# A change to a kernel

A Trainium2 kernel in raw Bass. Each change is traced through the code before it is run; then its result is given, and at the end why.

## The inputs

From the reference program:

~~~python
kernel_name = 'mk_vit_tower_postln_d1_tok_img256_r4_991035'
~~~

The reference program's inputs, by name, type and shape:

~~~text
x: float32 [16, 3, 128, 128]
L0_tok_conv_w: float32 [64, 3, 16, 16]
L0_tok_conv_b: float32 [64]
L0_tok_ln_w: float32 [64]
L0_tok_ln_b: float32 [64]
L0_tok_qkv_w: float32 [192, 64]
L0_tok_qkv_b: float32 [192]
L0_tok_proj_w: float32 [64, 64]
L0_tok_proj_b: float32 [64]
L0_tok_ff_w1: float32 [256, 64]
L0_tok_ff_b1: float32 [256]
L0_tok_ff_w2: float32 [64, 256]
L0_tok_ff_b2: float32 [64]
L0_attn_Wq: float32 [64, 64]
L0_attn_bq: float32 [64]
L0_attn_Wk: float32 [64, 64]
L0_attn_bk: float32 [64]
L0_attn_Wv: float32 [64, 64]
L0_attn_bv: float32 [64]
L0_attn_beta: float32 [2]
L0_ffn_ln1_w: float32 [64]
L0_ffn_ln2_w: float32 [64]
L0_ffn_wq: float32 [64, 64]
L0_ffn_wk: float32 [32, 64]
L0_ffn_wv: float32 [32, 64]
L0_ffn_wo: float32 [64, 64]
L0_ffn_router_w: float32 [8, 64]
L0_ffn_w1: float32 [8, 170, 64]
L0_ffn_w2: float32 [8, 64, 170]
L0_ffn_w3: float32 [8, 170, 64]
~~~

## The kernel

This version passes the check below. Parts that the changes do not touch are left out, as marked.

~~~python
import math
from contextlib import ExitStack
import concourse.bass as bass
from concourse import mybir
ALU = mybir.AluOpType
ACT = mybir.ActivationFunctionType
AX = mybir.AxisListType.X
F32 = mybir.dt.float32
F32R = mybir.dt.float32r
BF16 = mybir.dt.bfloat16
P = 128
B, C, IMG, PATCH = 16, 3, 128, 16
GRID = IMG // PATCH
N = GRID * GRID
D = 64
HALF = 64
COLS = B * N * D // P
HC = COLS // 2
KCH = C * PATCH * PATCH // P
W8 = B // 2
HEADS, HD = 8, 8
# ... lines 22 to 33 stand in the diff
XW = 2 * COLS + D
PACK_A = dict(ident=P, conv_b=1, centring=P, pos=N, ln_w=1, ln_b=1, ln2=1)
PACK_B = dict(ff1=FF, ff1_b=2, ff2=2 * D, ff2_b=1, wq=P, wk=P, wv=P, proj=P, bq=1, bk=1, bv=1, bp=1,
# ... lines 37 to 43 stand in the diff
    return sum(pack.values())
def columns(pack, name):
    at = 0
# ... lines 47 to 51 left out
def build(nc, x, pack_a, pack_b, pack_c, pack_d, pack_e, out):
    with ExitStack() as ctx:
        def sb(name, shape, dt=F32):
            return ctx.enter_context(nc.sbuf_tensor(name, shape, dt))
        made = {}
        def sem(name):
            if name not in made:
                made[name] = ctx.enter_context(nc.semaphore(name))
            return made[name]
        idle_bf = sb("idle_bf", [P, 512], BF16)
        PS = ctx.enter_context(nc.psum_tensor("PS", [P, 8, 512], F32))
# ... lines 63 to 66 left out
        up_hi = sb("up_hi", [P, 2 * CH * P], F32R)
        up_lo = sb("up_lo", [P, 2 * CH * P], F32R)
        down_w = sb("down_w", [P, DOWN_AT[CH]])
        def a(name):
            return A[:, columns(PACK_A, name)]
        def b(name):
            return Bp[:, columns(PACK_B, name)]
        def c(name):
            return Cp[:, columns(PACK_C, name)]
        shared_x = sb("shared_x", [P, KCH * XW])
        shared_p = sb("shared_p", [P, 4 * COLS])
# ... lines 78 to 83 left out
        squares = sb("squares", [P, COLS])
        normed = sb("normed", [P, COLS])
        sq_sums = sb("sq_sums", [P, 8])
        std = sb("std", [P, 8])
# ... lines 88 to 94 stand in the diff
        pos_b = sb("pos_b", [P, N])
        proj_bias = sb("proj_bias", [P, 1])
        h0 = sb("h0", [P, COLS])
# ... lines 98 to 103 left out
        vo = sb("vo", [P, 2, W8, 4, 2, HD + 1])
        r1 = sb("r1", [P, W8, HEADS])
# ... lines 106 to 109 left out
        bias = sb("bias", [P, N])
        q2_bias = sb("q2_bias", [P, 1])
        q2 = qf
        k2 = sb("k2", [P, COLS])
        v2 = sb("v2", [P, W8, D + 1])
        s2 = sb("s2", [P, COLS])
        on = s2[:, :].rearrange("q (w d) -> q w d", d=D)
        s2_top = sb("s2_top", [P, W8])
        s2_shift = sb("s2_shift", [P, COLS])
# ... lines 119 to 128 left out
        vo3 = sb("vo3", [P, 2, W8, FKV, 2, FHD + 1])
        k3_heads = shared_x[:, 0:W8 * 2 * N].rearrange("q (w h n) -> q w h n", w=W8, h=2)
        causal_bf = sb("causal_bf", [P, 8 * N], BF16)
        ident_bf = sb("ident_bf", [P, P], BF16)
        attended3 = attended
        h5 = f1
        h45 = attended
        h5n = normed
        parts = sb("parts", [P, W8, 2, N])
        xf = sb("xf", [P, 2, COLS], F32R)
        router_s = sb("router_s", [P, NE])
        router_parts = sb("router_parts", [P, 2, NE], F32R)
        gate = shared_f[:, 0:UPBUF * COLS].rearrange("q (k c) -> q k c", k=UPBUF)
        hh = shared_h[:, 0:CH * 2 * COLS].rearrange("q (c s t) -> q c s t", c=CH, s=2)
        small = {k: sb("r_" + k, [P, 8, NE]) for k in
                 ("low", "logits", "shift", "exp", "prob", "same1", "rank1", "one1", "prob2", "same2", "rank2", "one2",
# ... lines 145 to 154 stand in the diff
            return consts[:, n:n + 1]
        def tiles(t):
            return t[:, :].rearrange("q (t d) -> q t d", d=D)
        def half(t, g):
            return t[:, g * HC:(g + 1) * HC]
        def vo_part(h2, p, g):
            return vo[HALF * h2:HALF * h2 + HALF, p, 4 * g:4 * g + 4, :, h2, 0:HD]
        def vo3_part(h2, p, g):
# ... lines 163 to 179 stand in the diff
            for k in range(KCH):
                sp.dma_start(x_sb[:, k, :], x[k]).then_inc(sem(f"x_loaded{k}"), 16)
            sp.dma_start(A[:, :], pack_a).then_inc(sem("pack_a_loaded"), 16)
            sp.dma_start(Bp[:, :], pack_b).then_inc(sem("pack_b_loaded"), 16)
# ... lines 184 to 194 stand in the diff
            ident = a("ident")
            def stay_awake(n, bank, cols=512):
                for _ in range(n):
                    mm(PS[:, bank, 0:cols], idle_bf[:, 0:P], idle_bf[:, 0:cols], start=True, stop=True)
            def conv_products(k):
                pe.wait_ge(sem(f"x_loaded{k}"), 16)
                for g in range(2):
                    for s in range(2):
                        first = s * COLS + g * HC
# ... lines 204 to 224 left out
            def values(src, w, wide, bank, g):
                for u in (2 * g, 2 * g + 1):
                    at = (u % 2) * 2 * wide
# ... lines 228 to 255 left out
            for g in range(2):
                pe.wait_ge(sem("f1_ready"), g + 1)
                cols = slice(g * HC, (g + 1) * HC)
# ... lines 259 to 280 left out
            def mix1(w):
# ... lines 282 to 286 left out
                for s in range(2):
                    r = slice(HALF * s, HALF * s + HALF)
                    for ch in range(4):
                        at = ((w % 4) * 4 + ch) * wide
# ... lines 291 to 293 left out
            def mixed_to_features(name, bank, g):
                pe.wait_ge(sem(name + "_divided"), g + 1)
                for w in range(4 * g, 4 * g + 4):
                    for s in range(2):
                        r = slice(HALF * s, HALF * s + HALF)
                        t = mm(PS[r, bank, (w % 4) * N:(w % 4 + 1) * N], on[r, w, :], ident[r, r], start=True, stop=True)
                t.then_inc(sem(name + "_back"), 1)
            def project1(g):
# ... lines 302 to 308 stand in the diff
                    stay_awake(2, 1)
                if w >= 1:
                    turn1(w - 1)
# ... lines 312 to 330 left out
            pe.wait_ge(sem("pack_c_loaded"), 16)
            for g in range(2):
                pe.wait_ge(sem("h3_ready"), g + 1)
# ... lines 334 to 340 stand in the diff
                   start=True, stop=True, skip_group_check=True)
                pe.wait_ge(sem("k2_dve"), g + 1)
                for w in range(4 * g, 4 * g + 4):
# ... lines 344 to 358 left out
            for g in range(2):
                pe.wait_ge(sem("v2_ready"), g + 1)
                pe.wait_ge(sem("att2_probs"), g + 1)
                for u in (2 * g, 2 * g + 1):
                    for s in range(2):
                        for p in range(2):
                            r = slice(HALF * p, HALF * p + HALF)
                            at = ((u % 2) * 2 + s) * (D + 1)
# ... lines 367 to 375 left out
            for g in range(2):
                pe.wait_ge(sem("h4f_ready"), g + 1)
                cols = slice(g * HC, (g + 1) * HC)
# ... lines 379 to 383 left out
            def scores3(g, hg):
# ... lines 385 to 391 left out
                for w in range(4 * g, 4 * g + 4):
                    for s in range(2):
                        rows = slice(HALF * s + 32 * hg, HALF * s + 32 * hg + 32)
# ... lines 395 to 405 left out
            def mix3(i):
                g, ch = i // 2, i % 2
# ... lines 408 to 411 left out
                for w in range(4 * g, 4 * g + 4):
                    for s in range(2):
                        r = slice(HALF * s, HALF * s + HALF)
                        at = ((w % 4) * FKV + ch) * wide
                        t = mm(PS[r, 3 + 4 * g, at:at + wide],
                               probs[:, i % 2, (w % 4) * P + s * HALF:(w % 4) * P + (s + 1) * HALF],
                               vo3[:, w % 2, (w // 2) * 2 + s, ch].rearrange("q e d -> q (e d)"), start=True, stop=True)
# ... lines 419 to 426 stand in the diff
                values(h4f, c("fv"), FKV * FHD, 3 + 4 * g, g).then_inc(sem("v3_mm"), 1)
            turn3(0)
            scores3(1, 0)
# ... lines 430 to 451 left out
            for g in range(2):
                pe.wait_ge(sem("parts_ready"), g + 1)
                for s in range(2):
                    for u in (2 * g, 2 * g + 1):
# ... lines 456 to 462 stand in the diff
                           router_parts[:, :, :].rearrange("q l e -> q (l e)"), start=True, stop=True)
# ... lines 464 to 512 stand in the diff
            def bring_table(func):
                f(table_use[:, :], const(1.0), func)
            def roots(name, dst, factor, eps):
                for g in range(2):
                    act.wait_ge(sem(name + "_sq_sum"), g + 1)
                    f(dst[:, 4 * g:4 * g + 4], sq_sums[:, 4 * g:4 * g + 4], ACT.Sqrt, scale=factor, bias=const(eps))\
                        .then_inc(sem(name + "_std"), 1)
            def squares_of(name, ready, count, src):
                for g in range(2):
                    act.wait_ge(sem(ready), count[g])
                    f(half(squares, g), half(src, g), ACT.Square).then_inc(sem(name + "_squared"), 1)
            def gelus(name, u_banks):
                for g in range(2):
                    act.wait_ge(sem(name + "_up"), g + 1)
                    for m in range(2):
                        f(hidden[:, m, :, g * HC:(g + 1) * HC],
                          PS[:, u_banks[g]:u_banks[g] + 2, m * HC:(m + 1) * HC],
                          ACT.Gelu_apprx_tanh, bias=b("ff1_b")[:, m:m + 1]).then_inc(sem(name + "_gelu"), 1)
            act.wait_ge(sem("consts_made"), 1)
# ... lines 532 to 534 left out
            f(half(emb, 0), PS[:, 4, 0:HC], ACT.Identity, bias=a("conv_b")).then_inc(sem("emb_ready0"), 1)
            for g in range(2):
                act.wait_ge(sem("emb_centred"), g + 1)
                f(half(squares, g), PS[:, CENTRED_BANKS[g], 0:HC], ACT.Square).then_inc(sem("ln0_squared"), 1)
# ... lines 539 to 542 left out
            for g in range(2):
                act.wait_ge(sem("ffn1_down"), g + 1)
                f(half(f1, g), PS[:, 6 + g, 0:HC], ACT.Identity, bias=b("ff2_b")).then_inc(sem("f1_ready"), 1)
            def queries1(g):
                act.wait_ge(sem("q1_mm"), g + 1)
                f(half(qf, g), PS[:, 2 * g, 0:HC], ACT.Identity, bias=b("bq")).then_inc(sem("q1_act"), 1)
            def last_heads1(g):
                act.wait_ge(sem("kf_ready"), g + 1)
                for h in range(5, 8):
                    t = f(k_heads[:, 4 * g:4 * g + 4, h, :], half(kf, g).rearrange("q (w n) -> q w n", n=N), ACT.Copy,
                          scale=b("head_mask")[:, h:h + 1])
                t.then_inc(sem("k1_act"), 1)
            def values1(g):
                act.wait_ge(sem("v1_mm"), g + 1)
                src = PS[HALF:P, 4 + g, 0:HC].rearrange("q (t c e d) -> q t c e d", t=4, c=4, e=2)
                for h2_ in range(2):
                    t = f(vo_part(h2_, 1, g), src[:, :, :, h2_, :], ACT.Copy)
# ... lines 560 to 566 stand in the diff
            between = [queries1, last_heads1, values1]
            for w in range(W8):
                act.wait_ge(sem("att1_turned"), w + 1)
                if w >= 2:
                    act.wait_ge(sem("att1_mixed"), w - 1)
                f(probs[:, w % 2, :], PS[:, w % 2, :], ACT.Exp, scale=scale1).then_inc(sem("att1_probs"), 1)
                if w < len(between):
                    between[w](1)
                if w + 1 in UP_STEPS:
                    cols = up_columns(w + 1)
                    f(up_hi[:, cols], up_w[:, cols], ACT.Copy, scale=a("ln2")).then_inc(sem("up_high_act"), 1)
            for g in range(2):
# ... lines 579 to 585 stand in the diff
                    .then_inc(sem("q2_act"), 1)
            for g in range(2):
                act.wait_ge(sem("att2_turned"), g + 1)
# ... lines 589 to 592 left out
            for g in range(2):
                at = slice(4 * g, 4 * g + 4)
# ... lines 595 to 598 left out
            for g in range(2):
                act.wait_ge(sem("h4_turned"), g + 1)
                f(half(h4f, g), PS[:, 4 * g, 0:HC], ACT.Copy, scale=c("ln1")).then_inc(sem("h4f_ready"), 1)
            bring_table(ACT.Exp)
            for g in range(2):
                act.wait_ge(sem("kr_ready"), g + 1)
                for h in range(2):
# ... lines 606 to 612 stand in the diff
                    for p in range(2):
                        src = PS[HALF * p:HALF * (p + 1), 3 + 4 * g, 0:P].rearrange(
                            "q (t c d) -> q t c d", t=4, c=FKV)
                        t = f(vo3_part(h2_, p, g), src, ACT.Copy)
                t.then_inc(sem("v3_ready"), 1)
            scale3 = float(FHD) ** -0.5
            for i in range(4):
# ... lines 620 to 622 left out
                f(probs[:, i % 2, :], PS[:, 2 + 4 * (i % 2), :], ACT.Exp, scale=scale3).then_inc(sem("att3_probs"), 1)
            bring_table(ACT.Sqrt)
            for g in range(2):
                act.wait_ge(sem("att3_back"), g + 1)
                f(half(attended3, g), PS[:, 2 + 4 * g, 0:HC], ACT.Copy).then_inc(sem("att3_ready"), 1)
            for g in range(2):
                act.wait_ge(sem("fo_mm"), g + 1)
                f(half(squares, g), PS[:, 4 * g, 0:HC], ACT.Square).then_inc(sem("rms2_squared"), 1)
# ... lines 631 to 636 left out
            for g in range(2):
                act.wait_ge(sem("parts_turned"), g + 1)
                f(half(xf[:, 1], g), PS[:, TURNED_BANKS[1][g], 0:HC], ACT.Copy).then_inc(sem("xf_ready1"), 1)
            for n in range(2 * CH):
                act.wait_ge(sem("up_mm"), 2 * n + 1)
                if n >= UPBUF:
# ... lines 643 to 652 stand in the diff
            g_.memset(idle_bf[:, :], 0.0).then_inc(sem("idle_made"), 1)
            for n, value in enumerate(CONSTS):
# ... lines 655 to 690 stand in the diff
            def block_sums(name, w, n):
                v.reduce_sum(means[:, 0:n], w.rearrange("q (n d) -> q n d", d=D), AX).then_inc(sem(name + "_sum"), 1)
            def less_means(name, w, n):
# ... lines 694 to 700 left out
            def sum_squares(name, g):
                ve.wait_ge(sem(name + "_squared"), g + 1)
                v.reduce_sum(sq_sums[:, 4 * g:4 * g + 4], tiles(squares)[:, 4 * g:4 * g + 4], AX)\
                    .then_inc(sem(name + "_sq_sum"), 1)
            def invert(name, g, dst, src):
                ts = slice(4 * g, 4 * g + 4)
                ve.wait_ge(sem(name + "_std"), g + 1)
                v.reciprocal(dst[:, ts], src[:, ts]).then_inc(sem(name + "_rstd"), 1)
            def scale(name, g, dst, src, by):
                ts = slice(4 * g, 4 * g + 4)
                ve.wait_ge(sem(name + "_rstd"), g + 1)
                return v.tensor_tensor(tiles(dst)[:, ts], tiles(src)[:, ts], by[:, ts].unsqueeze(2).to_broadcast([P, 4, D]),
                                       ALU.mult)
            ve.wait_ge(sem("pack_a_loaded"), 16)
            ve.wait_ge(sem("conv_summed"), 2)
            v.tensor_scalar(half(emb, 1), PS[:, 5, 0:HC], a("conv_b"), None, ALU.add).then_inc(sem("emb_ready1"), 1)
# ... lines 717 to 719 left out
            for g in range(2):
# ... lines 721 to 723 left out
                v.tensor_tensor(tiles(normed)[:, ts], PS[:, CENTRED_BANKS[g], 0:HC].rearrange("q (t d) -> q t d", d=D),
                                rstd[:, ts].unsqueeze(2).to_broadcast([P, 4, D]), ALU.mult).then_inc(sem("ln0_normed"), 1)
            ve.wait_ge(sem("pack_b_loaded"), 16)
            ve.wait_ge(sem("proj_bv"), 1)
            v.tensor_tensor(proj_bias[:, :], PS[:, 3, 0:1], b("bp"), ALU.add).then_inc(sem("proj_bias_made"), 1)
            ve.wait_ge(sem("pos_b_made"), 1)
            places = pos_b[:, :].unsqueeze(1).to_broadcast([P, W8 // 2, N])
            for g in range(2):
                ve.wait_ge(sem("emb_turned"), g + 1)
                v.scalar_tensor_tensor(out=half(h0, g).rearrange("q (w n) -> q w n", n=N),
                                       in0=PS[:, 4 + g, 0:HC].rearrange("q (w n) -> q w n", n=N), scalar=a("ln_w"), in1=places,
                                       op0=ALU.mult, op1=ALU.add).then_inc(sem("ffn1_in"), 1)
            ve.wait_ge(sem("up_w_loaded"), 16)
            v.tensor_scalar(up_hi[:, 0:UP_FIRST], up_w[:, 0:UP_FIRST], a("ln2"), None, ALU.mult).then_inc(sem("up_high_dve"), 1)
            def up_low(cols):
                v.scalar_tensor_tensor(out=up_lo[:, cols], in0=up_w[:, cols], scalar=a("ln2"), in1=up_hi[:, cols].bitcast(F32),
                                       op0=ALU.mult, op1=ALU.subtract).then_inc(sem("up_split"), 1)
# ... lines 741 to 743 left out
                centre("av", c("av"), 2).then_inc(sem("v2_centred"), 1)
                ve.wait_ge(sem("v2_centred"), 1)
                centre("abv", c("abv"), 1).then_inc(sem("v2_centred"), 1)
# ... lines 747 to 754 stand in the diff
                ve.wait_ge(sem("k1_mm"), g + 1)
                v.tensor_scalar(half(kf, g), PS[:, 2 * g + 1, 0:HC], b("bk"), None, ALU.add).then_inc(sem("kf_ready"), 1)
# ... lines 757 to 762 left out
            def values1(g):
                ve.wait_ge(sem("v1_mm"), g + 1)
                src = PS[0:HALF, 4 + g, 0:HC].rearrange("q (t c e d) -> q t c e d", t=4, c=4, e=2)
                for h2_ in range(2):
                    t = v.tensor_copy(vo_part(h2_, 0, g), src[:, :, :, h2_, :])
# ... lines 768 to 774 stand in the diff
                ve.wait_ge(sem(name + "_scores"), n + 1)
                if n >= 2:
                    ve.wait_ge(sem(name + "_turned"), n - 1)
                tops = top[:, n % 2, :].rearrange("q (b h) -> q b h", b=2)
                v.reduce_max(tops, rows, AX).then_inc(sem(name + "_top"), 1)
# ... lines 780 to 783 left out
            def divide(name, bank, g, heads, size):
# ... lines 785 to 787 left out
                v.reciprocal(rec, mix[:, :, :, size]).then_inc(sem(name + "_recip"), 1)
# ... lines 789 to 802 left out
                    ve.wait_ge(sem("pack_c_loaded"), 16)
# ... lines 804 to 816 left out
            centre("down", down_w[:, :], DOWN_AT[CH] // D).then_inc(sem("down_centred"), 1)
# ... lines 818 to 824 left out
            for g in range(2):
                ts = slice(4 * g, 4 * g + 4)
                rows = PS[:, 4 * g, 0:HC].rearrange("q (w n) -> q w n", n=N)
# ... lines 828 to 900 left out
                v.tensor_tensor(half(h45, g), PS[:, 4 * g, 0:HC], half(h4, g), ALU.add).then_inc(sem("h45_ready"), 1)
            def spread(name):
                return few[name][:, :].unsqueeze(2).to_broadcast([P, 8, NE])
            rank = c("rank").unsqueeze(1).to_broadcast([P, 8, NE])
            logit_parts = PS[:, 2, 0:16 * NE].rearrange("q (t l e) -> q t l e", l=2, e=NE)
            logits = small["logits"][:, :, :]
            routed = sem("router_step")
# ... lines 908 to 913 left out
            router_steps = [
# ... lines 915 to 937 left out
            def route(first, last):
                for n in range(first, last):
                    if n == 0:
                        ve.wait_ge(sem("router_exp"), 1)
                    else:
# ... lines 943 to 959 stand in the diff
                    v.tensor_tensor(small["shift"][:, :, :], logits, spread("top"), ALU.subtract).then_inc(sem("logits_read"), 1)
                if n == 9:
                    ve.wait_ge(sem("h45_ready"), 2)
                    ve.wait_ge(sem("down_centred"), 1)
                    block_sums("h45", h45[:, :], 8)
                if n == 13:
                    less_means("h45", h45[:, :], 8).then_inc(sem("h45_centred"), 1)
                if n >= ROUTE_FROM:
# ... lines 968 to 1011 stand in the diff
    def both(m):
        return np.concatenate([m, m], axis=0)
# ... lines 1014 to 1019 left out
    def col(vec):
        return both(vec.reshape(D, 1))
    def row(vec):
        return np.broadcast_to(vec.reshape(1, -1), (P, vec.size))
# ... lines 1024 to 1026 left out
        return np.ascontiguousarray(np.concatenate([parts[k] for k in names], axis=1))
# ... lines 1028 to 1033 left out
    pack_a = pack(PACK_A, dict(
        ident=np.eye(P, dtype=np.float32), conv_b=col(w("L0_tok_conv_b")),
        centring=np.kron(np.eye(2), np.eye(D) - 1.0 / D).astype(np.float32), pos=both(pe.T),
        ln_w=col(w("L0_tok_ln_w")), ln_b=col(w("L0_tok_ln_b")),
        ln2=col(w("L0_ffn_ln2_w"))))
# ... lines 1039 to 1058 left out
    causal = np.where(n[:, None] >= n[None, :], 0.0, -1e30).astype(np.float32)
    pack_c = pack(PACK_C, dict(
# ... lines 1061 to 1063 left out
        fq=diag(wq.reshape(D, D).T), fq_turned=diag(wq[:, turned].reshape(D, D).T),
        fk=diag(wk.reshape(D, D).T), fk_turned=diag(wk[:, turned].reshape(D, D).T),
        fv=diag(w("L0_ffn_wv").T), fo=diag(w("L0_ffn_wo").T), router=both(w("L0_ffn_router_w").T),
# ... lines 1067 to 1083 stand in the diff
    import numpy as np
    import concourse.bacc as bacc
    from concourse.bass_utils import run_bass_kernel_spmd
# ... lines 1087 to 1095 left out
~~~

## The check

Each version is built for the chip and then run in the instruction-level simulator with its race detector on. The run must end, and the outputs must be finite and agree with the reference within bounds. A version can fail by a data race, a semaphore race, a deadlock, NaN or inf, wrong values, a read of memory that it has not written, or a refusal by the build. The simulator fills memory that was never written with NaN and refuses most reads of bytes that still belong to an earlier tile.

## Change 1, to the kernel above

~~~diff
--- before.py
+++ after.py
@@ -22,12 +22,17 @@
 FF = 256
 FH, FHD, FKV = 4, 16, 2
 NE, HID = 8, 170
-CH = -(-NE * HID // P)
+REST = HID - P
+PER_REST = P // REST
+RESTS = -(-NE // PER_REST)
+CH = RESTS + NE
 UPBUF = 3
 UP_FIRST = 1408
 UP_STEPS = (3, 4, 5, 6)
 def experts_of(chunk):
-    return range(chunk * P // HID, min((chunk * P + P - 1) // HID, NE - 1) + 1)
+    if chunk < RESTS:
+        return range(chunk * PER_REST, min((chunk + 1) * PER_REST, NE))
+    return range(chunk - RESTS, chunk - RESTS + 1)
 DOWN_AT = [D * sum(len(experts_of(ch)) for ch in range(n)) for n in range(CH + 1)]
 EPS = 1e-5
 EPS_RMS = 1e-6
@@ -37,7 +42,7 @@
               head_mask=HEADS)
 PACK_C = dict(aq=P, ak=P, av=P, abq=1, abk=1, abv=D, beta=2, cosines=2 * N,
               fq=P, fq_turned=P, fk=P, fk_turned=P, fv=2 * FKV * FHD, fo=P, router=NE, rope_cos=N, rope_sin=N,
-              causal=2 * N, fhead_mask=FH // 2, rank=NE, ln1=1)
+              causal=2 * N, fhead_mask=FH // 2, rank=NE, ln1=1, pick=2 * NE)
 PACK_D = dict(up=2 * CH * P)
 PACK_E = dict(down=DOWN_AT[CH])
 def width(pack):
@@ -88,7 +93,6 @@
         rstd = sb("rstd", [P, 8])
         std_rms = sb("std_rms", [P, 8])
         rstd_rms = sb("rstd_rms", [P, 8])
-        spare = sb("spare", [P, 1])
         consts = sb("consts", [P, 4])
         euler = sb("euler", [P, 8, NE])
         table_use = sb("table_use", [P, 1])
@@ -145,10 +149,15 @@
                   "part1", "part2", "both", "weights")}
         few = {k: sb("r_" + k, [P, 8]) for k in
                ("top", "sum", "rsum", "first", "first_rank", "second", "second_rank", "total", "total_eps", "rtotal")}
-        weighted = shared_p[:, 2 * COLS:].rearrange("q (k e d) -> q k e d", k=2, e=NE)
-        mixed = s2[:, :].rearrange("q (u s d) -> q u s d", u=4, s=2)
-        h6 = s2_shift[:, :].rearrange("q (n d) -> q n d", d=D)
-        out_sb = k2[:, :].rearrange("q (n d) -> q n d", d=D)
+        route_parts = sb("route_parts", [P, 4, 2, 2 * NE])
+        route_rows = sb("route_rows", [4 * NE, COLS], F32R)
+        pick = sb("pick", [4 * NE, NE, P], F32R)
+        spread_w = shared_p[:, :].rearrange("q (k c) -> q k c", k=4)
+        product = shared_x[:, 0:NE * COLS].rearrange("q (e c) -> q e c", e=NE)
+        summed = s2
+        total6 = k2
+        h6 = s2_shift
+        out_sb = normed
         CONSTS = (1.0, EPS, EPS_RMS, EPS_RMS * EPS)
         def const(value):
             n = CONSTS.index(value)
@@ -163,17 +172,17 @@
             return vo3[HALF * h2:HALF * h2 + HALF, p, 4 * g:4 * g + 4, :, h2, 0:FHD]
         TURNED_BANKS = ((1, 6), (5, 2))
         UP_BANKS = (6, 3, 0)
-        DOWN_BANKS = (5, 2, 3, 4)
-        LAST_BANK = 6
-        ROUTE_FROM = 17
-        LAST_TILES = (4, 2, 2)
+        DOWN_BANKS = (5, 2, 3, 4, 0, 1, 5)
+        LAST_BANKS = (2, 3)
+        ROUTED_BANK = 7
+        SPREAD_BANKS = (6, 7)
+        FINAL_BANKS = (0, 1)
+        ROUTE_FROM = 14
         CENTRED_BANKS = (6, 1)
         def up_columns(w):
             wide = (2 * CH * P - UP_FIRST) // len(UP_STEPS)
             first = UP_FIRST + UP_STEPS.index(w) * wide
             return slice(first, first + wide)
-        def n_before(group):
-            return sum(LAST_TILES[:group])
         block = ctx.enter_context(nc.Block())
         @block.sync
         def _(sp):
@@ -184,11 +193,13 @@
             sp.dma_start(up_w[:, :], pack_d).then_inc(sem("up_w_loaded"), 16)
             sp.dma_start(Cp[:, :], pack_c).then_inc(sem("pack_c_loaded"), 16)
             sp.dma_start(down_w[:, :], pack_e).then_inc(sem("down_w_loaded"), 16)
-            for first, last, groups in ((0, 4, 1), (4, 8, 3)):
-                sp.wait_ge(sem("out_normed"), groups)
-                rows = out.rearrange("(t p) n d -> t (p n) d", p=2)[first:last].rearrange("t q d -> q t d")
-                sp.dma_start(rows, out_sb[:, first:last]).then_inc(sem("stored"), 16)
-            sp.wait_ge(sem("stored"), 32)
+            rows = out.rearrange("(s u p) n d -> s (p n) u d", s=2, p=2)
+            for g in range(2):
+                sp.wait_ge(sem("out_normed"), g + 1)
+                for s in range(2):
+                    sp.dma_start(rows[s][:, 2 * g:2 * g + 2], tiles(out_sb).rearrange("q (u s) d -> q u s d", s=2)[:, 2 * g:2 * g + 2, s])\
+                        .then_inc(sem("stored"), 16)
+            sp.wait_ge(sem("stored"), 64)
         @block.tensor
         def _(pe):
             mm, tp = nc.tensor.matmul, nc.tensor.transpose
@@ -302,7 +313,7 @@
                 pe.wait_ge(sem("att1_ready"), g + 1)
                 mm(PS[:, 2 + g, 0:HC], b("proj"), half(attended, g),
                    start=True, stop=True).then_inc(sem("proj_mm"), 1)
-            pe.wait_ge(sem("vo_made"), 1)
+            pe.wait_ge(sem("vo_set"), 3)
             for w in range(W8):
                 scores1(w)
                 if w == 1:
@@ -334,7 +345,7 @@
                 cols = slice(g * HC, (g + 1) * HC)
                 mm(PS[:, 4 * g, 0:HC], c("aq"), h3[:, cols], start=True, stop=True).then_inc(sem("q2_mm"), 1)
                 mm(PS[:, 4 * g + 1, 0:HC], c("ak"), h3[:, cols], start=True, stop=True).then_inc(sem("k2_mm"), 1)
-            pe.wait_ge(sem("bias_made"), 1)
+            pe.wait_ge(sem("bias_made"), 2)
             for g in range(2):
                 pe.wait_ge(sem("q2_act"), g + 1)
                 mm(PS[:, 4 * g, 0:HC].rearrange("q (w n) -> q w n", n=N), ident, bias[:, :].unsqueeze(1).to_broadcast([P, 4, N]),
@@ -419,8 +430,7 @@
                 t.then_inc(sem("att3_mixed"), 1)
             def open3(g):
                 mm(PS[:, 4 * g, 0:HC], ident, half(h4, g), start=True, stop=True, skip_group_check=True)
-            pe.wait_ge(sem("causal_made"), 1)
-            pe.wait_ge(sem("ident_bf_made"), 1)
+            pe.wait_ge(sem("masks_made"), 2)
             scores3(0, 0)
             scores3(0, 1)
             for g in range(2):
@@ -456,7 +466,7 @@
                         t = tp(PS[:, TURNED_BANKS[s][g], (u % 2) * P:(u % 2 + 1) * P], parts[:, 2 * u + s].rearrange("q l d -> q (l d)"), ident)
                 t.then_inc(sem("parts_turned"), 1)
             def router_products():
-                pe.wait_ge(sem("router_made"), 1)
+                pe.wait_ge(sem("router_made"), 3)
                 for t8 in range(8):
                     u, s = t8 // 2, t8 % 2
                     t = mm(PS[:, 2, t8 * 2 * NE:(t8 + 1) * 2 * NE], xf[:, s, u * P:(u + 1) * P],
@@ -464,49 +474,70 @@
                 t.then_inc(sem("logits_mm"), 1)
             pe.wait_ge(sem("xf_ready0"), 2)
             pe.wait_ge(sem("up_split"), 1 + len(UP_STEPS))
-            for s in range(2):
-                for ch in range(CH):
-                    n = s * CH + ch
-                    if n == 1:
-                        pe.wait_ge(sem("h45_ready"), 2)
-                    if n >= UPBUF:
-                        pe.wait_ge(sem("hh_ready"), n - UPBUF + 1)
-                    for v in range(2):
-                        at = (2 * ch + v) * P
-                        mm(PS[:, UP_BANKS[n % UPBUF] + v, :], up_hi[:, at:at + P], xf[:, s, :], start=True, stop=False)
-                        t = mm(PS[:, UP_BANKS[n % UPBUF] + v, :], up_lo[:, at:at + P], xf[:, s, :], start=False, stop=True)
-                        t.then_inc(sem("up_mm"), 1)
-                    if n == 1:
-                        pe.wait_ge(sem("xf_ready1"), 2)
-                        router_products()
+            for n in range(2 * CH):
+                ch, s = n // 2, n % 2
+                if n == 1:
+                    pe.wait_ge(sem("xf_ready1"), 2)
+                    router_products()
+                    pe.wait_ge(sem("h45_ready"), 2)
+                if n >= UPBUF:
+                    pe.wait_ge(sem("hh_ready"), n - UPBUF + 1)
+                for v in range(2):
+                    at = (2 * ch + v) * P
+                    mm(PS[:, UP_BANKS[n % UPBUF] + v, :], up_hi[:, at:at + P], xf[:, s, :], start=True, stop=False)
+                    t = mm(PS[:, UP_BANKS[n % UPBUF] + v, :], up_lo[:, at:at + P], xf[:, s, :], start=False, stop=True)
+                    t.then_inc(sem("up_mm"), 1)
+            def expert_down(e, bank, tok):
+                pe.wait_ge(sem("hh_ready"), 2 * (RESTS + e + 1))
+                for ch, at in ((RESTS + e, DOWN_AT[RESTS + e]), (e // PER_REST, DOWN_AT[e // PER_REST] + e % PER_REST * D)):
+                    for s in range(2):
+                        r = slice(HALF * s, HALF * s + HALF)
+                        t = mm(PS[r, bank, tok], down_w[:, at:at + D], hh[:, ch, s, tok],
+                               start=(ch == RESTS + e), stop=(ch < RESTS))
+                t.then_inc(sem("down_mm"), 1)
+            def routes_to_rows():
+                pe.wait_ge(sem("route_split"), 1)
+                for u in range(4):
+                    t = mm(PS[0:4 * NE, ROUTED_BANK, u * P:(u + 1) * P], route_parts[:, u].rearrange("q l k -> q (l k)"), ident,
+                           start=True, stop=True)
+                t.then_inc(sem("routes_turned"), 1)
+            def spread_routes(e):
+                pe.wait_ge(sem("route_rows_made"), 1)
+                if e >= 2:
+                    pe.wait_ge(sem("routes_out"), e - 1)
+                mm(PS[:, SPREAD_BANKS[e % 2], :], pick[:, e, :], route_rows[:, :], start=True, stop=True)\
+                    .then_inc(sem("routes_spread"), 1)
             pe.wait_ge(sem("down_centred"), 1)
-            for n in range(8):
-                s, u = n // 4, n % 4
-                if n % 4 == 0:
-                    pe.wait_ge(sem("hh_ready"), CH * (s + 1))
-                if n == 1:
-                    pe.wait_ge(sem("logits_read"), 1)
-                if n == 2:
-                    pe.wait_ge(sem("hh_ready"), 2 * CH)
-                if n >= 4:
-                    pe.wait_ge(sem("tile_weighted"), n - 3)
-                bank = DOWN_BANKS[n % 4]
-                tok = slice(u * P, (u + 1) * P)
-                for ch in range(CH):
-                    groups = [experts_of(ch)]
-                    if n == 7 and 3 in groups[0] and 4 in groups[0]:
-                        groups = [range(3, 4), range(4, 5)]
-                    for ex in groups:
-                        last_half = n == 7 and ex[0] >= 4
-                        if n == 7 and ex[0] == 4 and len(groups) == 2:
-                            t.then_inc(sem("down_mm"), 1)
-                        first = DOWN_AT[ch] + (ex[0] - experts_of(ch)[0]) * D
-                        for r in (slice(0, HALF), slice(HALF, P)) if len(ex) == 1 else (slice(0, P),):
-                            t = mm(PS[r, LAST_BANK if last_half else bank, ex[0] * D:(ex[-1] + 1) * D],
-                                   hh[:, ch, s, u * P + r.start:u * P + r.stop],
-                                   down_w[:, first:first + len(ex) * D], start=(ch == 0 or (last_half and len(groups) == 2)),
-                                   stop=(ch == CH - 1), skip_group_check=True)
-                t.then_inc(sem("down_mm"), 1)
+            pe.wait_ge(sem("logits_read"), 1)
+            pe.wait_ge(sem("masks_made"), 3)
+            every = slice(0, COLS)
+            expert_down(0, DOWN_BANKS[0], every)
+            expert_down(1, DOWN_BANKS[1], every)
+            pe.wait_ge(sem("hh_ready"), 2 * CH)
+            expert_down(2, DOWN_BANKS[2], every)
+            routes_to_rows()
+            expert_down(3, DOWN_BANKS[3], every)
+            spread_routes(0)
+            spread_routes(1)
+            expert_down(4, DOWN_BANKS[4], every)
+            spread_routes(2)
+            spread_routes(3)
+            expert_down(5, DOWN_BANKS[5], every)
+            spread_routes(4)
+            spread_routes(5)
+            pe.wait_ge(sem("expert_weighted"), 1)
+            expert_down(6, DOWN_BANKS[6], every)
+            spread_routes(6)
+            spread_routes(7)
+            for g in range(2):
+                pe.wait_ge(sem("expert_weighted"), 2 + g)
+                expert_down(7, LAST_BANKS[g], slice(g * HC, (g + 1) * HC))
+            pe.wait_ge(sem("expert_weighted"), 6)
+            for g in range(2):
+                pe.wait_ge(sem("total6_ready"), g + 1)
+                for u in (2 * g, 2 * g + 1):
+                    t = tp(PS[:, FINAL_BANKS[g], (u % 2) * P:(u % 2 + 1) * P], total6[:, u * P:(u + 1) * P], ident)
+                t.then_inc(sem("total6_turned"), 1)
         @block.scalar
         def _(act):
             f = nc.scalar.activation
@@ -560,7 +591,7 @@
                 t.then_inc(sem("v1_act"), 1)
             queries1(0)
             last_heads1(0)
-            act.wait_ge(sem("vo_made"), 1)
+            act.wait_ge(sem("vo_set"), 3)
             values1(0)
             bring_table(ACT.Exp)
             scale1 = float(HD) ** -0.5
@@ -579,7 +610,7 @@
                 act.wait_ge(sem("att1_back"), g + 1)
                 f(half(attended, g), PS[:, g, 0:HC], ACT.Copy).then_inc(sem("att1_ready"), 1)
             gelus("ffn2", (4, 0))
-            act.wait_ge(sem("bias_made"), 1)
+            act.wait_ge(sem("bias_made"), 2)
             for g in range(2):
                 act.wait_ge(sem("q2_mm"), g + 1)
                 f(half(q2, g), PS[:, 4 * g, 0:HC], ACT.Identity, scale=float(D) ** -0.5, bias=q2_bias[:, :])\
@@ -606,7 +637,7 @@
                     t = f(k3_heads[:, 4 * g:4 * g + 4, h, :], half(kr, g).rearrange("q (w n) -> q w n", n=N),
                           ACT.Copy, scale=c("fhead_mask")[:, h:h + 1])
                 t.then_inc(sem("k3_ready"), 1)
-            act.wait_ge(sem("vo3_made"), 1)
+            act.wait_ge(sem("vo_set"), 6)
             for g in range(2):
                 act.wait_ge(sem("v3_mm"), g + 1)
                 for h2_ in range(2):
@@ -643,10 +674,17 @@
                     act.wait_ge(sem("hh_ready"), n - UPBUF + 1)
                 f(gate[:, n % UPBUF, :], PS[:, UP_BANKS[n % UPBUF], :], ACT.Silu).then_inc(sem("gated"), 1)
             bring_table(ACT.Sqrt)
-            for n in range(len(LAST_TILES)):
-                at = slice(n_before(n), n_before(n + 1))
-                act.wait_ge(sem("lnf_sq_sum"), n + 1)
-                f(std[:, at], sq_sums[:, at], ACT.Sqrt, scale=1.0 / D, bias=const(EPS)).then_inc(sem("lnf_std"), 1)
+            act.wait_ge(sem("routes_turned"), 1)
+            f(route_rows[:, :], PS[0:4 * NE, ROUTED_BANK, :], ACT.Copy).then_inc(sem("route_rows_made"), 1)
+            for e in range(NE):
+                act.wait_ge(sem("routes_spread"), e + 1)
+                if e >= 4:
+                    act.wait_ge(sem("expert_weighted"), e - 3)
+                f(spread_w[:, e % 4, :], PS[:, SPREAD_BANKS[e % 2], :], ACT.Copy).then_inc(sem("routes_out"), 1)
+            for g in range(2):
+                act.wait_ge(sem("h6_ready"), g + 1)
+                f(half(squares, g), half(h6, g), ACT.Square).then_inc(sem("lnf_squared"), 1)
+            roots("lnf", std, 1.0 / D, EPS)
         @block.gpsimd
         def _(pool):
             g_ = nc.gpsimd
@@ -655,36 +693,43 @@
                 t = g_.memset(consts[:, n:n + 1], value)
             t.then_inc(sem("consts_made"), 1)
             g_.memset(v2[:, :, D:D + 1], 1.0)
-            g_.memset(euler[:, :, :], math.e).then_inc(sem("euler_made"), 1)
-            g_.memset(vo[:, :, :, :, :, :], 0.0).then_inc(sem("vo_zero"), 1)
+            g_.memset(euler[:, :, :], math.e).then_inc(sem("consts_made"), 1)
+            g_.memset(vo[:, :, :, :, :, :], 0.0).then_inc(sem("vo_set"), 1)
             for h2_ in range(2):
-                pool.wait_ge(sem("vo_zero"), h2_ + 1)
-                g_.memset(vo[HALF * h2_:HALF * h2_ + HALF, :, :, :, h2_, HD:HD + 1], 1.0).then_inc(sem("vo_zero"), 1)
-            pool.wait_ge(sem("vo_zero"), 3)
-            g_.memset(spare[:, 0:1], 0.0).then_inc(sem("vo_made"), 1)
-            g_.memset(vo3[:, :, :, :, :, :], 0.0).then_inc(sem("vo3_zero"), 1)
+                pool.wait_ge(sem("vo_set"), h2_ + 1)
+                g_.memset(vo[HALF * h2_:HALF * h2_ + HALF, :, :, :, h2_, HD:HD + 1], 1.0).then_inc(sem("vo_set"), 1)
+            pool.wait_ge(sem("vo_set"), 3)
+            g_.memset(vo3[:, :, :, :, :, :], 0.0).then_inc(sem("vo_set"), 1)
             for h2_ in range(2):
-                pool.wait_ge(sem("vo3_zero"), h2_ + 1)
-                g_.memset(vo3[HALF * h2_:HALF * h2_ + HALF, :, :, :, h2_, FHD:FHD + 1], 1.0).then_inc(sem("vo3_zero"), 1)
-            pool.wait_ge(sem("vo3_zero"), 3)
-            g_.memset(spare[:, 0:1], 0.0).then_inc(sem("vo3_made"), 1)
+                pool.wait_ge(sem("vo_set"), h2_ + 4)
+                g_.memset(vo3[HALF * h2_:HALF * h2_ + HALF, :, :, :, h2_, FHD:FHD + 1], 1.0).then_inc(sem("vo_set"), 1)
+            pool.wait_ge(sem("vo_set"), 6)
             pool.wait_ge(sem("pack_a_loaded"), 16)
             pool.wait_ge(sem("pack_c_loaded"), 16)
-            g_.tensor_scalar(router_s[:, :], c("router"), a("ln2"), None, ALU.mult).then_inc(sem("router_s"), 1)
-            pool.wait_ge(sem("router_s"), 1)
-            g_.tensor_copy(router_parts[:, 0], router_s[:, :]).then_inc(sem("router_h"), 1)
-            pool.wait_ge(sem("router_h"), 1)
+            g_.tensor_scalar(router_s[:, :], c("router"), a("ln2"), None, ALU.mult).then_inc(sem("router_made"), 1)
+            pool.wait_ge(sem("router_made"), 1)
+            g_.tensor_copy(router_parts[:, 0], router_s[:, :]).then_inc(sem("router_made"), 1)
+            pool.wait_ge(sem("router_made"), 2)
             g_.tensor_tensor(router_parts[:, 1], router_s[:, :], router_parts[:, 0].bitcast(F32),
                              ALU.subtract).then_inc(sem("router_made"), 1)
             g_.tensor_copy(causal_bf[:, :].rearrange("q (t n) -> q t n", t=4),
-                           c("causal").unsqueeze(1).to_broadcast([P, 4, 2 * N])).then_inc(sem("causal_made"), 1)
-            g_.tensor_copy(ident_bf[:, :], a("ident")).then_inc(sem("ident_bf_made"), 1)
+                           c("causal").unsqueeze(1).to_broadcast([P, 4, 2 * N])).then_inc(sem("masks_made"), 1)
+            g_.tensor_copy(ident_bf[:, :], a("ident")).then_inc(sem("masks_made"), 1)
             for g in range(2):
                 pool.wait_ge(sem("rope_q"), g + 1)
                 g_.tensor_tensor(half(q3, g), half(rope[:, 2], g), half(rope[:, 3], g), ALU.add).then_inc(sem("q3_ready"), 1)
-            pool.wait_ge(sem("euler_made"), 1)
+            g_.tensor_copy(pick[:, :, :].rearrange("k e (s d) -> k e s d", d=D),
+                           c("pick")[0:4 * NE].rearrange("k (e s) -> k e s", s=2).unsqueeze(3).to_broadcast([4 * NE, NE, 2, D]))\
+                .then_inc(sem("masks_made"), 1)
+            pool.wait_ge(sem("consts_made"), 2)
             pool.wait_ge(sem("logits_read"), 1)
             g_.tensor_tensor(small["exp"][:, :, :], euler[:, :, :], small["shift"][:, :, :], ALU.pow).then_inc(sem("router_exp"), 1)
+            for e in range(1, NE - 1):
+                pool.wait_ge(sem("expert_weighted"), e + 1)
+                if e > 1:
+                    pool.wait_ge(sem("experts_summed"), e - 1)
+                g_.tensor_tensor(summed[:, :], product[:, 0] if e == 1 else summed[:, :], product[:, e], ALU.add)\
+                    .then_inc(sem("experts_summed"), 1)
         @block.vector
         def _(ve):
             v = nc.vector
@@ -747,8 +792,8 @@
             def make_bias():
                 v.tensor_scalar(q2_bias[:, :], c("abq"), float(D) ** -0.5, None, ALU.mult)
                 v.tensor_scalar(bias[:, :], c("cosines")[:, N:2 * N], c("beta")[:, 1:2], None, ALU.mult)\
-                    .then_inc(sem("bias_part"), 1)
-                ve.wait_ge(sem("bias_part"), 1)
+                    .then_inc(sem("bias_made"), 1)
+                ve.wait_ge(sem("bias_made"), 1)
                 v.scalar_tensor_tensor(out=bias[:, :], in0=c("cosines")[:, 0:N], scalar=c("beta")[:, 0:1], in1=bias[:, :],
                                        op0=ALU.mult, op1=ALU.add).then_inc(sem("bias_made"), 1)
             def keys1(g):
@@ -768,7 +813,7 @@
                 t.then_inc(sem("v1_dve"), 1)
             keys1(0)
             first_heads1(0, range(5))
-            ve.wait_ge(sem("vo_made"), 1)
+            ve.wait_ge(sem("vo_set"), 3)
             values1(0)
             keys1(1)
             def shift(name, rows, n):
@@ -943,17 +988,17 @@
                         ve.wait_ge(routed, n + 1)
                     router_steps[n]().then_inc(routed, 1)
             for n in range(2 * CH):
-                s, ch = n // CH, n % CH
+                ch, s = n // 2, n % 2
                 ve.wait_ge(sem("gated"), n + 1)
                 ve.wait_ge(sem("up_mm"), 2 * n + 2)
                 v.tensor_tensor(hh[:, ch, s, :], PS[:, UP_BANKS[n % UPBUF] + 1, :], gate[:, n % UPBUF, :], ALU.mult)\
                     .then_inc(sem("hh_ready"), 1)
-                if n == 2:
+                if n == 0:
                     ve.wait_ge(sem("logits_mm"), 1)
                     v.tensor_copy(small["low"][:, :, :], logit_parts[:, :, 1]).then_inc(sem("logits_step"), 1)
                     ve.wait_ge(sem("logits_step"), 1)
                     v.tensor_tensor(logits, logit_parts[:, :, 0], small["low"][:, :, :], ALU.add).then_inc(sem("logits_step"), 1)
-                if n == 3:
+                if n == 1:
                     ve.wait_ge(sem("logits_step"), 2)
                     v.reduce_max(few["top"][:, :], logits, AX).then_inc(routed, 1)
                     ve.wait_ge(routed, 1)
@@ -968,44 +1013,34 @@
                     route(n - ROUTE_FROM, n - ROUTE_FROM + 1)
             route(2 * CH - ROUTE_FROM, len(router_steps))
             ve.wait_ge(routed, len(router_steps) + 1)
+            routes = small["weights"][:, :, :].rearrange("q (u s) e -> q u (s e)", s=2)
+            v.tensor_copy(route_parts[:, :, 0, :].bitcast(F32R), routes).then_inc(routed, 1)
+            ve.wait_ge(routed, len(router_steps) + 2)
+            v.tensor_tensor(route_parts[:, :, 1, :], routes, route_parts[:, :, 0, :], ALU.subtract).then_inc(sem("route_split"), 1)
+            for e in range(NE - 1):
+                ve.wait_ge(sem("down_mm"), e + 1)
+                ve.wait_ge(sem("routes_out"), e + 1)
+                v.tensor_tensor(product[:, e], PS[:, DOWN_BANKS[e], :], spread_w[:, e % 4], ALU.mult)\
+                    .then_inc(sem("expert_weighted"), 1)
+            ve.wait_ge(sem("routes_out"), NE)
+            for g in range(2):
+                cols = slice(g * HC, (g + 1) * HC)
+                ve.wait_ge(sem("down_mm"), NE + g)
+                v.tensor_tensor(product[:, NE - 1, cols], PS[:, LAST_BANKS[g], cols], spread_w[:, (NE - 1) % 4, cols], ALU.mult)\
+                    .then_inc(sem("expert_weighted"), 1)
+                ve.wait_ge(sem("experts_summed"), NE - 2)
+                ve.wait_ge(sem("expert_weighted"), NE + g)
+                v.tensor_tensor(half(total6, g), product[:, NE - 1, cols], half(summed, g), ALU.add)\
+                    .then_inc(sem("total6_ready"), 1)
             ve.wait_ge(sem("h45_centred"), 1)
-            def sum_last(n):
-                at = slice(n_before(n), n_before(n + 1))
-                ve.wait_ge(sem("h6_ready"), parts_done)
-                v.tensor_tensor(tiles(squares)[:, at], h6[:, at], h6[:, at], ALU.mult).then_inc(sem("lnf_squared"), 1)
-                ve.wait_ge(sem("lnf_squared"), n + 1)
-                v.reduce_sum(sq_sums[:, at], tiles(squares)[:, at], AX).then_inc(sem("lnf_sq_sum"), 1)
-            def finish(n):
-                at = slice(n_before(n), n_before(n + 1))
-                ve.wait_ge(sem("lnf_std"), n + 1)
-                v.reciprocal(rstd[:, at], std[:, at]).then_inc(sem("lnf_rstd"), 1)
-                ve.wait_ge(sem("lnf_rstd"), n + 1)
-                v.tensor_tensor(out_sb[:, at], h6[:, at], rstd[:, at].unsqueeze(2).to_broadcast([P, at.stop - at.start, D]),
-                                ALU.mult).then_inc(sem("out_normed"), 1)
-            group, parts_done = 0, 0
-            for n in range(8):
-                s, u = n // 4, n % 4
-                for k in range(2 if n == 7 else 1):
-                    ex = slice(4 * k, 4 * k + 4) if n == 7 else slice(0, NE)
-                    bank = LAST_BANK if k else DOWN_BANKS[n % 4]
-                    ve.wait_ge(sem("down_mm"), parts_done + 1)
-                    w = weighted[:, parts_done % 2, ex]
-                    v.tensor_tensor(w, PS[:, bank, ex.start * D:ex.stop * D].rearrange("q (e d) -> q e d", d=D),
-                                    small["weights"][:, 2 * u + s, ex].unsqueeze(2).to_broadcast([P, ex.stop - ex.start, D]),
-                                    ALU.mult).then_inc(sem("tile_weighted"), 1)
-                    ve.wait_ge(sem("tile_weighted"), parts_done + 1)
-                    v.reduce_sum(mixed[:, u, s, :], w.rearrange("q e d -> q d e"), AX).then_inc(sem("tile_mixed"), 1)
-                    ve.wait_ge(sem("tile_mixed"), parts_done + 1)
-                    base = h6[:, n] if k else h45[:, (2 * u + s) * D:(2 * u + s + 1) * D]
-                    v.tensor_tensor(h6[:, n], mixed[:, u, s, :], base, ALU.add).then_inc(sem("h6_ready"), 1)
-                    parts_done += 1
-                if n + 1 in (n_before(1), n_before(2), n_before(3)):
-                    sum_last(group)
-                    group += 1
-                if n == n_before(1):
-                    finish(0)
-            finish(1)
-            finish(2)
+            for g in range(2):
+                ve.wait_ge(sem("total6_turned"), g + 1)
+                v.tensor_tensor(half(h6, g), PS[:, FINAL_BANKS[g], 0:HC], half(h45, g), ALU.add).then_inc(sem("h6_ready"), 1)
+            for g in range(2):
+                sum_squares("lnf", g)
+            for g in range(2):
+                invert("lnf", g, rstd, std)
+                scale("lnf", g, out_sb, h6, rstd).then_inc(sem("out_normed"), 1)
 def layouts(np, t):
     def w(name):
         return np.asarray(t[name])
@@ -1067,17 +1102,18 @@
         rope_cos=both(np.tile(cos, (FH, 1))), rope_sin=both(np.tile(sign * sin, (FH, 1))),
         causal=both(np.tile(causal, (1, 2))),
         fhead_mask=(feature // FHD % (FH // 2) == np.arange(FH // 2)[None, :]).astype(np.float32),
-        rank=row(np.arange(NE, 0, -1).astype(np.float32)), ln1=col(w("L0_ffn_ln1_w"))))
-    up = np.zeros((2, CH * P, D), np.float32)
+        rank=row(np.arange(NE, 0, -1).astype(np.float32)), ln1=col(w("L0_ffn_ln1_w")),
+        pick=np.where(np.arange(P)[:, None] < 4 * NE, (np.arange(P)[:, None] % NE == np.arange(2 * NE)[None, :] // 2)
+                      & (np.arange(P)[:, None] // NE % 2 == np.arange(2 * NE)[None, :] % 2), False).astype(np.float32)))
+    up = np.zeros((CH, 2, P, D), np.float32)
     down = np.zeros((P, DOWN_AT[CH]), np.float32)
     w2 = w("L0_ffn_w2").transpose(0, 2, 1)
-    for v, name in enumerate(("L0_ffn_w1", "L0_ffn_w3")):
-        up[v, :NE * HID] = w(name).reshape(NE * HID, D)
-    up = up.reshape(2, CH, P, D).transpose(1, 0, 2, 3)
     for ch in range(CH):
         for n, ex in enumerate(experts_of(ch)):
-            r0, r1 = max(ch * P, ex * HID), min((ch + 1) * P, (ex + 1) * HID)
-            down[r0 - ch * P:r1 - ch * P, DOWN_AT[ch] + n * D:DOWN_AT[ch] + (n + 1) * D] = w2[ex, r0 - ex * HID:r1 - ex * HID]
+            rows, part = (slice(n * REST, (n + 1) * REST), slice(P, HID)) if ch < RESTS else (slice(0, P), slice(0, P))
+            for v, name in enumerate(("L0_ffn_w1", "L0_ffn_w3")):
+                up[ch, v, rows] = w(name)[ex, part]
+            down[rows, DOWN_AT[ch] + n * D:DOWN_AT[ch] + (n + 1) * D] = w2[ex, part]
     pack_d = np.ascontiguousarray(both(up.reshape(2 * CH * P, D).T))
     return dict(x=np.ascontiguousarray(np.concatenate([pixels, conv], axis=2)), pack_a=pack_a, pack_b=pack_b, pack_c=pack_c, pack_d=pack_d, pack_e=down)
 def kernel(**inputs):
~~~

### Trace

1. The diff, in order.
- Constants: `REST`=42, `PER_REST`=3, `RESTS`=3, `CH`=11; `experts_of` redrawn; `pick=2*NE` added to `PACK_C`; `spare` dropped.
- Buffers: new `route_parts`, `route_rows`, `pick`; aliases `spread_w` (shared_p), `product` (shared_x), `summed`=s2, `total6`=k2, `h6`=s2_shift, `out_sb`=normed.
- Bank tables and `ROUTE_FROM`=14.
- SP: four stores, `stored` 64.
- PE: merged semaphores (`vo_set`, `bias_made`, `masks_made`, `router_made`); up loop now ch-major; `expert_down`, routes turned and spread, final transposes.
- ACT: route rows, spread copies, squares, roots.
- Pool: merged counts, `pick`, expert sums.
- DVE: split, weighting, total, norm.
- Host: `pick`, `up`, `down`.

2. Sizes. Old `CH` is ceil(1360/128)=11, so `hh`, `up_hi` and `pack_d` keep their sizes. `experts_of` gives 3,3,2 and eight singles: 16 blocks, `DOWN_AT[CH]`=1024 against 18 blocks before, 512 bytes less per partition. New bytes: 512 + 2048 + 4096 + 64. Net growth is about 6.2 KB per partition; the full total cannot be formed from the printed lines, so a small risk stays.

3. Merged semaphores. `vo_set`: memset 1, gated memsets 2 and 3, `pool.wait_ge(sem("vo_set"), 3)`, vo3 4, 5, 6. The vo3 increments come only after 3, and waits for 3 and 6 match. Can `masks_made` reach 2 through the later `pick` copy? It is third on Pool; every core takes Pool instructions in order and completion joins all cores, so the third completes after the first two. `consts_made` 1 then 2 goes likewise. `bias_made` goes 1, own wait, 2, and consumers wait 2. `router_made` is 3 after gated steps. These close.

4. Up loop. n=0 (ch 0, s 0) writes banks 6, 7. At n=1 PE waits `xf_ready1` 2, writes logits to bank 2 (a turned bank whose reads `xf_ready1` covers), then waits `h45_ready` 2 before banks 3, 4. Does DVE at n=0, waiting `logits_mm`, block PE? `h45_ready` is incremented above the DVE loop and `xf_ready1` comes before ACT's gating loop, so PE proceeds. n=3 reuses bank 6 after `hh_ready` 1. Last, n=21: ch 10, s 1, banks 6, 7, `hh_ready` 22. No cycle.

5. Down products. Expert 0: chunks 3 and 0, wait 8, which is the count after n=7. Expert 7: chunks 10 and 2, column `DOWN_AT[2]+64`, wait 22. `hh` holds a neighbour's rows in rest chunks, but `down` is zero in those rows and columns; unused rows of `up` are zero, giving 0. The two halves open accumulation groups in one bank interleaved: s=0 start, s=1 start, s=0 stop, s=1 stop. Does the second start destroy the first? The Trainium skill's PSUM page says `first_mm` clears only the quadrants written; rows 0-63 and 64-127 are disjoint quadrants. The data is right; whether the group check objects is not shown.

6. Bank reuse. Experts 0 and 1 take banks 5 and 2, outside the up banks; `logits_read` covers bank 2. Experts 2 to 5 take 3, 4, 0, 1 after `hh_ready` 22, which also implies ACT's gate reads. Expert 6 reuses 5 after `expert_weighted` 1. Expert 7 takes bank 2 after count 2 and bank 3 after count 3, matching experts 1 and 2. The final transposes take 0 and 1 after count 6, covering experts 4 and 5. Same-bank access by PE and DVE, the PSUM collision of the skill's page, is excluded.

7. Routes. `route_parts` columns run l*16+s*8+e; `pick` row p matches p%8=e and p//8%2=s, so the spread sums high and low into half s. The high part is rounded through `bitcast(F32R)`, so the copy keeps it. Rows 0-31 of bank 7 are written four times with start: bits clear, data stays. `route_rows_made` comes before spread 1 reuses bank 7.

8. Spread pace. Spread e=2 waits `routes_out` 1; e=7 waits 6. ACT e=4 waits `expert_weighted` 1, freeing slot 0; e=7 waits 4, freeing slot 3. Is there a circle? PE at spread 7 needs ACT e=5, which needs weighted 2, which needs `down_mm` 2 and `routes_out` 2: both earlier. Expert 6's wait for weighted 1 needs `down_mm` 1 and `routes_out` 1. It runs.

9. Sums. Pool e=1 waits weighted 2 and reads `product` 0 and 1; e=2 waits 3 and `experts_summed` 1; e=6 waits 7 and 5, total 6=`NE-2`. DVE's halves wait `down_mm` 8 and 9, increment weighted to 8 and 9, wait the same, then add `summed`. `down_mm` totals 7+2=9. All bytes read are written first, and Pool touches SBUF alone.

10. Tail. The transpose of `total6` tile u gives columns u*128+s*64+d, which is `h45`'s (2u+s)*D layout. `lnf_squared`, `lnf_sq_sum`, `lnf_std`, `lnf_rstd` each count 1, 2. The store index 4s+u matches the old t. Four stores add 64. `down_centred` and `h45_centred` keep the mean removed. `logits_read` follows at n=1 and the centring at 9 and 13 comes before routing at 14.

11. Aliases. `product` uses 4096 of 6528 columns of `shared_x`. ACT's first `spread_w` write follows `routes_turned`, behind PE and DVE's whole attention phase; other aliases stand in omitted lines. `summed`, `total6`, `h6` take buffers already reused late, and `normed` is rewritten by DVE at the end.

12. Operands. `pick` copy has three free dims with zero stride on d; the F32R product has K=32, M=128, N=512; each DVE product has one PSUM input. Nine semaphore names are added and twelve dropped.

13. Weighing: no fault follows from the printed lines. The riskiest access is the reuse of banks 5, 2 and 3, closed by `pe.wait_ge(sem("expert_weighted"), 2 + g)` and the wait for 1. What remains is space and the group check. The forecast is a pass.

Verdict before the run: it passes the check (chance of passing: 77 in 100).

### Result

The version passed the check.

## Why change 1 passed

A near version failed with a data race:

~~~text
RaceCondition: Serialization hazard (Pool instruction with Q7 core 0 writing SBUF partitions 64-79 then Pool instruction with Q7 core 4 writing SBUF partitions 64-79): the earlier instruction is Pool instruction #17 and engine Pool is only synchronized with Pool instructions through #16 when the current instruction issues; two Q7 cores both reading, or both writing, the same 16 SBUF partitions at the same time can corrupt data and hang the Pool engine (seen on trn2 hardware). Make the Pool engine wait for the earlier instruction's completion before it issues the current one.
Earlier instruction:
[cut]
~~~

From that version to this one:

~~~diff
--- before.py
+++ after.py
@@ -704,4 +704,5 @@
                 pool.wait_ge(sem("vo_set"), h2_ + 4)
                 g_.memset(vo3[HALF * h2_:HALF * h2_ + HALF, :, :, :, h2_, FHD:FHD + 1], 1.0).then_inc(sem("vo_set"), 1)
+            pool.wait_ge(sem("vo_set"), 6)
             pool.wait_ge(sem("pack_a_loaded"), 16)
             pool.wait_ge(sem("pack_c_loaded"), 16)
~~~

The tightest place is Pool's start-up. The third `vo3` memset, `g_.memset(vo3[HALF * h2_:HALF * h2_ + HALF, ...], 1.0)` with `h2_`=1, starts at partition 64, so core 0 writes partitions 64-79. The next Pool compute instruction, `g_.tensor_scalar(router_s[:, :], c("router"), a("ln2"), ...)`, starts at partition 0, so core 4 writes 64-79. The rule comes from the message: two cores must not write the same 16 partitions at once. The GPSIMD page of the Trainium skill adds that consecutive Pool instructions are no barrier between cores.

`pool.wait_ge(sem("vo_set"), 6)` closes this, since the sixth increment is that memset's completion. The near version differs by that line alone. In the message #17 is that memset, and Pool is "only synchronized with Pool instructions through #16"; the `tensor_scalar` is likely the second of the pair. The pack waits do not help, because they follow DMAs.

The earlier kernel was protected by `pool.wait_ge(sem("vo3_zero"), 3)`. For `vo`, `pool.wait_ge(sem("vo_set"), 3)` does the same.

On a chip. No chip run of this version is shown, and a pass in the simulator leaves that open.

The trace in hindsight. The forecast was right, but no step weighed the deciding risk. Step 3 only noted "waits for 3 and 6 match", a count check, and did not ask which cores write partitions 64-79 before and after Pool's wait for 6. Step 12 is false: "Nine semaphore names are added" should be eleven, since `vo_set` and `masks_made` are new as well; the twelve dropped are right. Step 11 rested on omitted lines for the older uses of the aliased buffers. The pass settles, for the checker, the space doubt of step 2 and the group-check doubt of step 5.

To carry over. When a change rewrites or merges the semaphores around Pool instructions whose start partitions differ (64, then 0), check that Pool itself waits for the earlier one's completion before issuing the next, even where their buffers do not overlap.
